# Deep-interest recommender kernel in raw Bass: use of the shared `small` PSUM bank at tile start, and the forms of waits on TensorE and VectorE

A Trainium2 kernel in raw Bass, reviewed for correctness before it was run.

## The reference

~~~python
import numpy as np
import jax
import jax.numpy as jnp
def _softmax(x, axis=-1):
    return jax.nn.softmax(x, axis=axis)
def _gelu(x):
    return jax.nn.gelu(x, approximate=True)
def _silu(x):
    return jax.nn.silu(x)
def _sigmoid(x):
    return jax.nn.sigmoid(x)
def _layernorm(x, axis=-1, eps=1e-05):
    m = jnp.mean(x, axis=axis, keepdims=True)
    v = jnp.var(x, axis=axis, keepdims=True)
    return (x - m) / jnp.sqrt(v + eps)
def _scatter_add(tgt, idx, src, axis=0):
    return tgt.at[idx].add(src)
def _segment_sum(src, seg, n):
    return jax.ops.segment_sum(src, seg, n)
kernel_name = 'mk_rec_standalone_d1_rec_r8_d6fe87'
def setup_inputs(seed: int=0):
    np.random.seed(seed)
    _w = jnp.asarray
    def _rec_inputs():
        import jax
        import jax.numpy as jnp
        _rk = jax.random.key(seed)
        r_dense_inputs = -0.00608245 + 1.00131 * jax.random.normal(jax.random.fold_in(_rk, 1), (2048, 8), jnp.float32)
        r_sparse_inputs = jnp.stack([jax.random.randint(jax.random.fold_in(jax.random.fold_in(_rk, 2), 0), (2048,), 20, 99981, jnp.int32), jax.random.randint(jax.random.fold_in(jax.random.fold_in(_rk, 2), 1), (2048,), 8, 12498, jnp.int32), jax.random.randint(jax.random.fold_in(jax.random.fold_in(_rk, 2), 2), (2048,), 23, 99994, jnp.int32)], axis=1)
        r_seq_inputs = jax.random.randint(jax.random.fold_in(_rk, 3), (2048, 40, 2), 0, 12500, jnp.int32)
        r_item_inputs = jnp.stack([jax.random.randint(jax.random.fold_in(jax.random.fold_in(_rk, 4), 0), (2048,), 9, 99996, jnp.int32), jax.random.randint(jax.random.fold_in(jax.random.fold_in(_rk, 4), 1), (2048,), 15, 99995, jnp.int32)], axis=1)
        return (r_dense_inputs, r_sparse_inputs, r_seq_inputs, r_item_inputs)
    r_dense_inputs, r_sparse_inputs, r_seq_inputs, r_item_inputs = _rec_inputs()
    def _L0_rec_setup():
        import jax, jax.numpy as jnp
        import numpy as np
        B, L, NB = (1024, 40, 2)
        V, E = (12500, 64)
        NS, ND = (3, 8)
        D = NB * E
        ALL = D + D + (ND + NS * E)
        NEG_INF = -2.0 ** 32 + 1
        BN_EPS = 0.001
        def prelu(x, alpha):
            return jnp.where(x > 0, x, alpha * x)
        key = jax.random.key(seed)
        ks = jax.random.split(key, 20)
        inp = {'dense_inputs': jax.random.normal(ks[0], (B, ND), jnp.float32), 'sparse_inputs': jax.random.randint(ks[1], (B, NS), 0, V), 'seq_inputs': jax.random.randint(ks[2], (B, L, NB), 0, V), 'item_inputs': jax.random.randint(ks[3], (B, NB), 0, V), 'emb_sparse': jax.random.uniform(ks[4], (NS, V, E), jnp.float32, -0.05, 0.05), 'emb_seq': jax.random.uniform(ks[5], (NB, V, E), jnp.float32, -0.05, 0.05), 'att_W1': jax.random.normal(ks[6], (4 * D, 80), jnp.float32) * 0.05, 'att_b1': jnp.zeros((80,), jnp.float32), 'att_W2': jax.random.normal(ks[7], (80, 40), jnp.float32) * 0.05, 'att_b2': jnp.zeros((40,), jnp.float32), 'att_Wf': jax.random.normal(ks[8], (40, 1), jnp.float32) * 0.05, 'att_bf': jnp.zeros((1,), jnp.float32), 'bn_gamma': jnp.ones((ALL,), jnp.float32), 'bn_beta': jnp.zeros((ALL,), jnp.float32), 'bn_mean': jnp.zeros((ALL,), jnp.float32), 'bn_var': jnp.ones((ALL,), jnp.float32), 'ffn_W1': jax.random.normal(ks[9], (ALL, 80), jnp.float32) * 0.05, 'ffn_b1': jnp.zeros((80,), jnp.float32), 'ffn_a1': jnp.full((80,), 0.25, jnp.float32), 'ffn_W2': jax.random.normal(ks[10], (80, 40), jnp.float32) * 0.05, 'ffn_b2': jnp.zeros((40,), jnp.float32), 'ffn_a2': jnp.full((40,), 0.25, jnp.float32), 'out_W': jax.random.normal(ks[11], (40, 1), jnp.float32) * 0.05, 'out_b': jnp.zeros((1,), jnp.float32)}
        return inp
    _L0_rec_all = _L0_rec_setup()
    _L0_rec_in = {k: v for k, v in _L0_rec_all.items() if k in ('emb_sparse', 'emb_seq', 'att_W1', 'att_b1', 'att_W2', 'att_b2', 'att_Wf', 'att_bf', 'bn_gamma', 'bn_beta', 'bn_mean', 'bn_var', 'ffn_W1', 'ffn_b1', 'ffn_a1', 'ffn_W2', 'ffn_b2', 'ffn_a2', 'out_W', 'out_b')}
    del _L0_rec_all
    return {'r_dense_inputs': r_dense_inputs, 'r_sparse_inputs': r_sparse_inputs, 'r_seq_inputs': r_seq_inputs, 'r_item_inputs': r_item_inputs, 'L0_rec_emb_sparse': _L0_rec_in['emb_sparse'], 'L0_rec_emb_seq': _L0_rec_in['emb_seq'], 'L0_rec_att_W1': _L0_rec_in['att_W1'], 'L0_rec_att_b1': _L0_rec_in['att_b1'], 'L0_rec_att_W2': _L0_rec_in['att_W2'], 'L0_rec_att_b2': _L0_rec_in['att_b2'], 'L0_rec_att_Wf': _L0_rec_in['att_Wf'], 'L0_rec_att_bf': _L0_rec_in['att_bf'], 'L0_rec_bn_gamma': _L0_rec_in['bn_gamma'], 'L0_rec_bn_beta': _L0_rec_in['bn_beta'], 'L0_rec_bn_mean': _L0_rec_in['bn_mean'], 'L0_rec_bn_var': _L0_rec_in['bn_var'], 'L0_rec_ffn_W1': _L0_rec_in['ffn_W1'], 'L0_rec_ffn_b1': _L0_rec_in['ffn_b1'], 'L0_rec_ffn_a1': _L0_rec_in['ffn_a1'], 'L0_rec_ffn_W2': _L0_rec_in['ffn_W2'], 'L0_rec_ffn_b2': _L0_rec_in['ffn_b2'], 'L0_rec_ffn_a2': _L0_rec_in['ffn_a2'], 'L0_rec_out_W': _L0_rec_in['out_W'], 'L0_rec_out_b': _L0_rec_in['out_b']}
def reference(r_dense_inputs, r_sparse_inputs, r_seq_inputs, r_item_inputs, L0_rec_emb_sparse, L0_rec_emb_seq, L0_rec_att_W1, L0_rec_att_b1, L0_rec_att_W2, L0_rec_att_b2, L0_rec_att_Wf, L0_rec_att_bf, L0_rec_bn_gamma, L0_rec_bn_beta, L0_rec_bn_mean, L0_rec_bn_var, L0_rec_ffn_W1, L0_rec_ffn_b1, L0_rec_ffn_a1, L0_rec_ffn_W2, L0_rec_ffn_b2, L0_rec_ffn_a2, L0_rec_out_W, L0_rec_out_b):
    import jax
    import jax.numpy as jnp
    def _L0_rec_ref(dense_inputs, sparse_inputs, seq_inputs, item_inputs, emb_sparse, emb_seq, att_W1, att_b1, att_W2, att_b2, att_Wf, att_bf, bn_gamma, bn_beta, bn_mean, bn_var, ffn_W1, ffn_b1, ffn_a1, ffn_W2, ffn_b2, ffn_a2, out_W, out_b):
        import jax, jax.numpy as jnp
        import numpy as np
        B, L, NB = (1024, 40, 2)
        V, E = (12500, 64)
        NS, ND = (3, 8)
        D = NB * E
        ALL = D + D + (ND + NS * E)
        NEG_INF = -2.0 ** 32 + 1
        BN_EPS = 0.001
        def prelu(x, alpha):
            return jnp.where(x > 0, x, alpha * x)
        mask = seq_inputs[:, :, 0] != 0
        other_info = jnp.concatenate([dense_inputs] + [emb_sparse[i][sparse_inputs[:, i]] for i in range(NS)], axis=-1)
        seq_embed = jnp.concatenate([emb_seq[i][seq_inputs[:, :, i]] for i in range(NB)], axis=-1)
        item_embed = jnp.concatenate([emb_seq[i][item_inputs[:, i]] for i in range(NB)], axis=-1)
        q = jnp.broadcast_to(item_embed[:, None, :], seq_embed.shape)
        info = jnp.concatenate([q, seq_embed, q - seq_embed, q * seq_embed], axis=-1)
        h = jax.nn.sigmoid(info @ att_W1 + att_b1)
        h = jax.nn.sigmoid(h @ att_W2 + att_b2)
        logits = (h @ att_Wf + att_bf)[..., 0]
        logits = jnp.where(mask, logits, NEG_INF)
        att = jax.nn.softmax(logits, axis=-1)
        user_info = jnp.einsum('bl,bld->bd', att, seq_embed)
        info_all = jnp.concatenate([user_info, item_embed, other_info], axis=-1)
        info_all = bn_gamma * (info_all - bn_mean) * jax.lax.rsqrt(bn_var + BN_EPS) + bn_beta
        info_all = prelu(info_all @ ffn_W1 + ffn_b1, ffn_a1)
        info_all = prelu(info_all @ ffn_W2 + ffn_b2, ffn_a2)
        return jax.nn.sigmoid(info_all @ out_W + out_b)
    y = _L0_rec_ref(r_dense_inputs, r_sparse_inputs, r_seq_inputs, r_item_inputs, L0_rec_emb_sparse, L0_rec_emb_seq, L0_rec_att_W1, L0_rec_att_b1, L0_rec_att_W2, L0_rec_att_b2, L0_rec_att_Wf, L0_rec_att_bf, L0_rec_bn_gamma, L0_rec_bn_beta, L0_rec_bn_mean, L0_rec_bn_var, L0_rec_ffn_W1, L0_rec_ffn_b1, L0_rec_ffn_a1, L0_rec_ffn_W2, L0_rec_ffn_b2, L0_rec_ffn_a2, L0_rec_out_W, L0_rec_out_b)
    return y
_drawn_inputs = setup_inputs
def setup_inputs(seed=0):
    import zlib
    import numpy as np
    out = dict(_drawn_inputs(seed))
    spreads = {'L0_rec_att_b1': (0.0, 2.0),
     'L0_rec_att_b2': (0.0, 2.0),
     'L0_rec_bn_gamma': (1.0, 0.6),
     'L0_rec_bn_beta': (0.0, 0.8),
     'L0_rec_bn_mean': (0.0, 0.8),
     'L0_rec_bn_var': (1.0, 0.6),
     'L0_rec_ffn_b1': (0.0, 2.0),
     'L0_rec_ffn_a1': (0.25, 0.6),
     'L0_rec_ffn_b2': (0.0, 2.0),
     'L0_rec_ffn_a2': (0.25, 0.6)}
    factors = {'r_dense_inputs': 8.0,
     'L0_rec_emb_sparse': 8.0,
     'L0_rec_emb_seq': 8.0,
     'L0_rec_att_W1': 64.0,
     'L0_rec_att_W2': 64.0,
     'L0_rec_att_Wf': 64.0,
     'L0_rec_ffn_W1': 8.0,
     'L0_rec_ffn_W2': 6.857}
    for name, (base, spread) in spreads.items():
        noise = np.random.default_rng([zlib.crc32(name.encode()), seed]).standard_normal(out[name].shape)
        drawn = base * np.exp(spread * noise) if base else spread * noise
        out[name] = jnp.asarray(drawn.astype(out[name].dtype))
    for name, factor in factors.items():
        out[name] = (out[name] * factor).astype(out[name].dtype)
    return out
~~~

## The kernel before

This version failed with a data race:

~~~text
PsumBankConflict: PSUM bank conflict (core 0): PE WRITE(small) and the earlier Activation READ(small) both use PSUM bank 6, partitions 0-31, and nothing orders them: the earlier instruction is Activation instruction #3 and engine PE is only synchronized with Activation instructions through #2. Two engines may not access one 2048-byte PSUM bank within the same 32-partition quadrant at the same time, reads included and whether or not their bytes overlap (here partitions 0-127 on Activation and 0-79 on PE): the bank is one single-ported RAM per partition and the hardware does not arbitrate. On trn2 the NEFF runs to completion and NRT reports TRAINIUM_NC_ERROR_TYPE_PSUM_COLLISION (NRT_EXEC_COMPLETED_WITH_ERR, code 1004), a colliding read can return corrupted data and a colliding Activation or DVE write is mostly dropped; measured for every pairing of a PE write, an Activation read or write and a DVE read or write in one block, clean across quadrants and across banks. Order the two with a semaphore wait, or put them on different banks. (neuron-cc's scheduler fences such pairs, in a pass concourse does not run; Tile serializes the accesses to each PSUM bank.)
Prior Instruction I-1171 : ACT Activation out=[dt.float32@x_set+128:[[640, 128], [1, 128]]] in=[dt.float32@small_set:[[512, 128], [1, 128]], dt.float32@bn_shift_set+1:[[5, 128], [1, 1]], dt.float32@bn_scale_set+1:[[5, 128], [1, 1]], 0] func=ActivationFunctionType.Identity 
[cut]
~~~

~~~python
from contextlib import ExitStack
import concourse.bass as bass
from concourse import mybir
F32 = mybir.dt.float32
I32 = mybir.dt.int32
ALU = mybir.AluOpType
ACT = mybir.ActivationFunctionType
AX = mybir.AxisListType
P = 128
MASKED = -2.0 ** 32 + 1
BN_EPS = 0.001
def build(nc, dense, sparse, seq, item, emb_sparse, emb_seq, att_w1, att_b1, att_w2, att_b2, att_wf, att_bf,
          bn_gamma, bn_beta, bn_mean, bn_var, ffn_w1, ffn_b1, ffn_a1, ffn_w2, ffn_b2, ffn_a2, out_w, out_b, out):
    ROWS, L, NB = seq.shape
    V, E = emb_seq.shape[1:]
    NS, ND = sparse.shape[1], dense.shape[1]
    D = NB * E
    A1, A2 = att_w2.shape
    H1, H2 = ffn_w2.shape
    TILES = ROWS // P
    PAIRS = TILES // 2
    G = 4
    GROUPS = L // G
    N = G * P
    SEQ, NI = L * NB, L * NB + NB
    NX = NI + NS
    UP = 64
    assert D == P and A2 <= UP and GROUPS == 10 and TILES % 2 == 0
    seq_table = emb_seq.rearrange("n v e -> (n v) e")
    sparse_table = emb_sparse.rearrange("n v e -> (n v) e")
    USER, ITEM, DENSE = (0, D), (D, D), (2 * D, ND)
    SPARSE_A, SPARSE_B = (2 * D + ND, 2 * E), (2 * D + ND + 2 * E, (NS - 2) * E)
    CHUNKS = [USER, ITEM, DENSE, SPARSE_A, SPARSE_B]
    ctx = ExitStack()
    with ctx:
        def sb(name, shape, dt=F32):
            return ctx.enter_context(nc.sbuf_tensor(name, shape, dt))
        def ps(name):
            return ctx.enter_context(nc.psum_tensor(name, [P, 512], F32))
        def sem(name):
            return ctx.enter_context(nc.semaphore(name))
        raw = sb("raw", [P, TILES + 1, NX], I32)
        wrap = sb("wrap", [P, NX])
        table_start = sb("table_start", [P, NX])
        idx = [sb(f"idx{h}", [P, NX], I32) for h in range(2)]
        masked = [sb(f"masked{h}", [P, L], I32) for h in range(2)]
        masked_logit = sb("masked_logit", [P, L])
        hist = sb("hist", [P, 2, L * D])
        items = sb("items", [P, 2, D])
        sparse_rows = sb("sparse_rows", [P, 2, NS * E])
        dense_rows = sb("dense_rows", [P, TILES, ND])
        dense_now = sb("dense_now", [P, ND])
        ident = sb("ident", [P, P])
        w1_raw = sb("w1_raw", [P, 4, A1])
        w1_item = sb("w1_item", [P, A1])
        w1_hist = sb("w1_hist", [P, A1])
        w1_prod = w1_raw[:, 3, :]
        b1 = sb("b1", [A1, 1])
        w2 = sb("w2", [A1, UP])
        b2 = sb("b2", [P, 1])
        wf = sb("wf", [P, 2])
        bf = sb("bf", [P, 1])
        fw1 = sb("fw1", [P, len(CHUNKS), H1])
        fb1 = sb("fb1", [H1, 1])
        fa1 = sb("fa1", [H1, 1])
        fw2 = sb("fw2", [H1, H2])
        fb2 = sb("fb2", [H2, 1])
        fa2 = sb("fa2", [H2, 1])
        ow = sb("ow", [H2, 1])
        ob = sb("ob", [1, 1])
        bn = sb("bn", [P, 4, len(CHUNKS)])
        bn_x = sb("bn_x", [P, 3, len(CHUNKS)])
        std = sb("std", [P, len(CHUNKS)])
        eps = sb("eps", [P, 1])
        bn_scale = sb("bn_scale", [P, len(CHUNKS)])
        bn_shift = sb("bn_shift", [P, len(CHUNKS)])
        hist_t = sb("hist_t", [P, 2, N])
        prod_t = sb("prod_t", [P, 2, N])
        hidden1 = sb("hidden1", [A1, 2, N])
        hidden2 = sb("hidden2", [P, N // 2])
        item_t = sb("item_t", [P, P])
        item_part = sb("item_part", [A1, P])
        logit = sb("logit", [P, L])
        neg_max = sb("neg_max", [P, 1])
        weight = sb("weight", [P, L])
        total = sb("total", [P, 1])
        inv_total = sb("inv_total", [P, 1])
        odd_sum = sb("odd_sum", [P, D])
        user = sb("user", [P, D])
        x = sb("x", [P, len(CHUNKS), P])
        z1 = sb("z1", [H1, P])
        n1 = sb("n1", [H1, P])
        y1 = sb("y1", [H1, P])
        z2 = sb("z2", [H2, P])
        n2 = sb("n2", [H2, P])
        y2 = sb("y2", [H2, P])
        score = sb("score", [1, ROWS])
        turned = [ps(f"turned{s}") for s in range(2)]
        pre1 = [ps(f"pre1{s}") for s in range(2)]
        pre2 = ps("pre2")
        logits = ps("logits")
        small = ps("small")
        sums = ps("sums")
        even_acc, odd_acc = sums[:, 0:D], sums[:, D:2 * D]
        idx_loaded = sem("idx_loaded")
        idx_rest_loaded = sem("idx_rest_loaded")
        att_weights_loaded = sem("att_weights_loaded")
        ffn_weights_loaded = sem("ffn_weights_loaded")
        stored = sem("stored")
        padded = sem("padded")
        dense_ready = sem("dense_ready")
        ident_zeroed = sem("ident_zeroed")
        ident_ready = sem("ident_ready")
        w1_ready = sem("w1_ready")
        bn_step = sem("bn_step")
        bn_ready = sem("bn_ready")
        std_ready = sem("std_ready")
        idx_ready = sem("idx_ready")
        idx_step = sem("idx_step")
        items_landed = [sem(f"items_landed{h}") for h in range(2)]
        sparse_landed = [sem(f"sparse_landed{h}") for h in range(2)]
        group_landed = [sem(f"group_landed{s}") for s in range(2)]
        group_ready = sem("group_ready")
        tile_consumed = sem("tile_consumed")
        group_turned = sem("group_turned")
        group_copied = sem("group_copied")
        product_ready = sem("product_ready")
        layer1_done = sem("layer1_done")
        item_added = sem("item_added")
        hidden1_ready = sem("hidden1_ready")
        layer2_done = sem("layer2_done")
        hidden2_ready = sem("hidden2_ready")
        item_turned = sem("item_turned")
        item_copied = sem("item_copied")
        item_part_done = sem("item_part_done")
        item_part_ready = sem("item_part_ready")
        logits_done = sem("logits_done")
        softmax_step = sem("softmax_step")
        max_ready = sem("max_ready")
        weights_ready = sem("weights_ready")
        sum_step = sem("sum_step")
        user_step = sem("user_step")
        user_ready = sem("user_ready")
        side_turned = sem("side_turned")
        side_copied = sem("side_copied")
        user_turned = sem("user_turned")
        user_copied = sem("user_copied")
        ffn1_done = sem("ffn1_done")
        z1_ready = sem("z1_ready")
        n1_ready = sem("n1_ready")
        y1_ready = sem("y1_ready")
        ffn2_done = sem("ffn2_done")
        z2_ready = sem("z2_ready")
        n2_ready = sem("n2_ready")
        y2_ready = sem("y2_ready")
        score_done = sem("score_done")
        score_ready = sem("score_ready")
        def wait(eng, semaphore, count):
            eng.wait_ge(semaphore, count)
            eng.nop(nofuse=True)
        block = ctx.enter_context(nc.Block())
        @block.sync
        def _(sp):
            seq_t = seq.rearrange("(t p) l n -> p t (l n)", p=P)
            item_tiles = item.rearrange("(t p) n -> p t n", p=P)
            sparse_tiles = sparse.rearrange("(t p) n -> p t n", p=P)
            with nc.allow_non_contiguous_dma(reason="short index rows and vectors by partition"):
                sp.dma_start(raw[:, 0, 0:SEQ], seq_t[:, 0, :]).then_inc(idx_loaded, 16)
                sp.dma_start(raw[:, 0, SEQ:NI], item_tiles[:, 0, :]).then_inc(idx_loaded, 16)
                sp.dma_start(raw[:, 0, NI:NX], sparse_tiles[:, 0, :]).then_inc(idx_loaded, 16)
                sp.dma_start(w1_raw[:, :, :], att_w1.rearrange("(c p) n -> p c n", p=P)).then_inc(att_weights_loaded, 16)
                sp.dma_start(b1[:, :], att_b1.rearrange("(p o) -> p o", o=1)).then_inc(att_weights_loaded, 16)
                sp.wait_ge(padded, 1)
                sp.dma_start(w2[:, 0:A2], att_w2).then_inc(att_weights_loaded, 16)
                for half in range(2):
                    rows = slice(UP * half, UP * half + A2)
                    sp.dma_start(b2[rows, :], att_b2.rearrange("(p o) -> p o", o=1)).then_inc(att_weights_loaded, 16)
                    sp.dma_start(wf[rows, half:half + 1], att_wf).then_inc(att_weights_loaded, 16)
                sp.dma_start(bf[:, :], att_bf.rearrange("(p o) -> p o", o=1).broadcast_to([P, 1]))\
                    .then_inc(att_weights_loaded, 16)
                sp.dma_start(raw[:, 1:TILES, 0:SEQ], seq_t[:, 1:TILES, :]).then_inc(idx_rest_loaded, 16)
                sp.dma_start(raw[:, 1:TILES, SEQ:NI], item_tiles[:, 1:TILES, :]).then_inc(idx_rest_loaded, 16)
                sp.dma_start(raw[:, 1:TILES, NI:NX], sparse_tiles[:, 1:TILES, :]).then_inc(idx_rest_loaded, 16)
                sp.dma_start(dense_rows[:, :, :], dense.rearrange("(t p) n -> p t n", p=P)).then_inc(ffn_weights_loaded, 16)
                for c, (first, k) in enumerate(CHUNKS):
                    sp.dma_start(fw1[0:k, c, :], ffn_w1[first:first + k, :]).then_inc(ffn_weights_loaded, 16)
                    for v, vector in enumerate((bn_gamma, bn_beta, bn_mean, bn_var)):
                        sp.dma_start(bn[0:k, v, c:c + 1], vector[first:first + k].rearrange("(p o) -> p o", o=1))\
                            .then_inc(ffn_weights_loaded, 16)
                for tile, vector in ((fb1, ffn_b1), (fa1, ffn_a1), (fb2, ffn_b2), (fa2, ffn_a2), (ob, out_b)):
                    sp.dma_start(tile[:, :], vector.rearrange("(p o) -> p o", o=1)).then_inc(ffn_weights_loaded, 16)
                sp.dma_start(fw2[:, :], ffn_w2).then_inc(ffn_weights_loaded, 16)
                sp.dma_start(ow[:, :], out_w).then_inc(ffn_weights_loaded, 16)
            sp.wait_ge(score_ready, TILES)
            sp.dma_start(out.rearrange("r o -> o r"), score[:, :]).then_inc(stored, 16)
            sp.wait_ge(stored, 16)
        ATT_LOADS = 16 * 8
        FFN_LOADS = 16 * (1 + 5 * len(CHUNKS) + 7)
        @block.gpsimd
        def _(gp):
            gp.memset(ident[:, :], 0.0).then_inc(ident_zeroed, 1)
            gp.wait_ge(ident_zeroed, 1)
            gp.affine_select(out=ident[:, :], in_=ident[:, :], compare_op=ALU.not_equal, fill=1.0, base=0,
                             pattern=[[-1, P]], channel_multiplier=1).then_inc(ident_ready, 1)
            def gather(rows, table, index, landed):
                gp.indirect_dma_start(rows, None, table, bass.IndirectOffsetOnAxis(ap=index, axis=0)).then_inc(landed, 16)
            with gp.Fori(0, PAIRS) as pair:
                for half in range(2):
                    tile = pair * 2 + half
                    wait(gp, idx_ready, tile + 1)
                    wait(gp, tile_consumed, tile + 1)
                    for n in range(NB):
                        gather(items[:, half, n * E:(n + 1) * E], seq_table, idx[half][:, SEQ + n:SEQ + n + 1],
                               items_landed[half])
                    for g in range(GROUPS):
                        for k in range(G * NB):
                            if g > 0 and k == 6:
                                gp.wait_ge(group_landed[(g - 1) % 2], 16 * G * NB * (tile * (GROUPS // 2) + (g - 1) // 2 + 1))
                                gp.nop(nofuse=True).then_inc(group_ready, 1)
                            c = g * G * NB + k
                            gather(hist[:, half, c * E:(c + 1) * E], seq_table, idx[half][:, c:c + 1], group_landed[g % 2])
                    for n in range(NS):
                        gather(sparse_rows[:, half, n * E:(n + 1) * E], sparse_table, idx[half][:, NI + n:NI + n + 1],
                               sparse_landed[half])
                    gp.wait_ge(group_landed[(GROUPS - 1) % 2], 16 * G * NB * (tile + 1) * (GROUPS // 2))
                    gp.nop(nofuse=True).then_inc(group_ready, 1)
        @block.tensor
        def _(pe):
            pe.sem_inc(tile_consumed, 2)
            pe.wait_ge(ident_ready, 1)
            pe.wait_ge(att_weights_loaded, ATT_LOADS)
            pe.wait_ge(w1_ready, 1)
            with pe.Fori(0, PAIRS) as pair:
                for half in range(2):
                    tile = pair * 2 + half
                    base = tile * GROUPS
                    def turn_group(g):
                        pe.wait_ge(group_ready, base + (g + 1))
                        for j in range(G):
                            step = g * G + j
                            last = nc.tensor.transpose(turned[g % 2][:, j * P:(j + 1) * P],
                                                       hist[:, half, step * D:(step + 1) * D], ident[:, :])
                        last.then_inc(group_turned, 1)
                    def layer1(g):
                        pe.wait_ge(group_copied, base + (g + 1))
                        nc.tensor.matmul(pre1[g % 2][0:A1, :], w1_hist[:, :], hist_t[:, g % 2, :], start=True, stop=False)
                        pe.wait_ge(product_ready, base + (g + 1))
                        nc.tensor.matmul(pre1[g % 2][0:A1, :], w1_prod, prod_t[:, g % 2, :], start=False, stop=True)\
                            .then_inc(layer1_done, 1)
                    def layer2(g):
                        pe.wait_ge(hidden1_ready, base + (g + 1))
                        for k in range(2):
                            last = nc.tensor.matmul(pre2[UP * k:UP * (k + 1), 0:N // 2], w2[:, :],
                                                    hidden1[:, g % 2, k * N // 2:(k + 1) * N // 2], start=True, stop=True)
                        last.then_inc(layer2_done, 1)
                    def logits_of(g):
                        pe.wait_ge(hidden2_ready, base + (g + 1))
                        for j in range(2):
                            last = nc.tensor.matmul(logits[:, g * G + 2 * j:g * G + 2 * j + 2],
                                                    hidden2[:, j * P:(j + 1) * P], wf[:, :], start=True, stop=True)
                        return last
                    pe.wait_ge(items_landed[half], 16 * NB * (pair + 1))
                    nc.tensor.transpose(small[:, 0:P], items[:, half, :], ident[:, :]).then_inc(item_turned, 1)
                    pe.wait_ge(item_copied, tile + 1)
                    nc.tensor.matmul(small[0:A1, P:2 * P], w1_item[:, :], item_t[:, :], start=True, stop=True)\
                        .then_inc(item_part_done, 1)
                    turn_group(0)
                    for g in range(GROUPS):
                        if g + 1 < GROUPS:
                            turn_group(g + 1)
                        layer1(g)
                        if g >= 2:
                            logits_of(g - 2)
                        if g >= 1:
                            layer2(g - 1)
                    logits_of(GROUPS - 2)
                    layer2(GROUPS - 1)
                    logits_of(GROUPS - 1).then_inc(logits_done, 1)
                    pe.wait_ge(ffn_weights_loaded, FFN_LOADS)
                    pe.wait_ge(item_part_ready, tile + 1)
                    pe.wait_ge(sparse_landed[half], 16 * NS * (pair + 1))
                    nc.tensor.transpose(small[:, 0:P], sparse_rows[:, half, 0:2 * E], ident[:, :])
                    nc.tensor.transpose(small[0:SPARSE_B[1], P:2 * P], sparse_rows[:, half, 2 * E:NS * E], ident[:, :])
                    pe.wait_ge(dense_ready, tile + 1)
                    nc.tensor.transpose(small[0:ND, 2 * P:3 * P], dense_now[:, :], ident[:, :])\
                        .then_inc(side_turned, 1)
                    pe.wait_ge(side_copied, tile + 1)
                    pe.wait_ge(user_ready, tile + 1)
                    nc.tensor.transpose(small[:, 3 * P:4 * P], user[:, :], ident[:, :]).then_inc(user_turned, 1)
                    pe.wait_ge(user_copied, tile + 1)
                    pe.sem_inc(tile_consumed, 1)
                    for c, (_, k) in enumerate(CHUNKS):
                        last = nc.tensor.matmul(small[0:H1, 0:P], fw1[0:k, c, :], x[0:k, c, :], start=(c == 0),
                                                stop=(c == len(CHUNKS) - 1))
                    last.then_inc(ffn1_done, 1)
                    pe.wait_ge(y1_ready, tile + 1)
                    nc.tensor.matmul(small[0:H2, 0:P], fw2[:, :], y1[:, :], start=True, stop=True).then_inc(ffn2_done, 1)
                    pe.wait_ge(y2_ready, tile + 1)
                    nc.tensor.matmul(small[0:1, 0:P], ow[:, :], y2[:, :], start=True, stop=True).then_inc(score_done, 1)
                    pe.wait_ge(score_ready, tile + 1)
        @block.scalar
        def _(act):
            act.wait_ge(ffn_weights_loaded, FFN_LOADS)
            act.wait_ge(padded, 1)
            nc.scalar.activation(std[:, :], bn[:, 3, :], ACT.Sqrt, bias=eps[:, :]).then_inc(std_ready, 1)
            act.wait_ge(bn_ready, 1)
            def normalised(c, region):
                k = CHUNKS[c][1]
                return nc.scalar.activation(x[0:k, c, :], region, ACT.Identity, scale=bn_scale[0:k, c:c + 1],
                                            bias=bn_shift[0:k, c:c + 1])
            with act.Fori(0, PAIRS) as pair:
                for half in range(2):
                    tile = pair * 2 + half
                    base = tile * GROUPS
                    def copy_group(g, slot):
                        act.wait_ge(group_turned, base + (g + 1))
                        nc.scalar.copy(hist_t[:, slot, :], turned[slot][:, :]).then_inc(group_copied, 1)
                    def sigmoid1(g, slot):
                        act.wait_ge(item_added, base + (g + 1))
                        nc.scalar.activation(hidden1[:, slot, :], pre1[slot][0:A1, :], ACT.Sigmoid).then_inc(hidden1_ready, 1)
                    def sigmoid2(g):
                        act.wait_ge(layer2_done, base + (g + 1))
                        nc.scalar.activation(hidden2[:, :], pre2[:, 0:N // 2], ACT.Sigmoid, bias=b2[:, :])\
                            .then_inc(hidden2_ready, 1)
                    act.wait_ge(item_turned, tile + 1)
                    nc.scalar.copy(item_t[:, :], small[:, 0:P]).then_inc(item_copied, 1)
                    normalised(1, small[:, 0:P])
                    act.wait_ge(item_part_done, tile + 1)
                    nc.scalar.activation(item_part[:, :], small[0:A1, P:2 * P], ACT.Identity, bias=b1[:, :])\
                        .then_inc(item_part_ready, 1)
                    copy_group(0, 0)
                    copy_group(1, 1)
                    sigmoid1(0, 0)
                    copy_group(2, 0)
                    sigmoid1(1, 1)
                    with act.Fori(0, (GROUPS - 4) // 2) as step:
                        for s in range(2):
                            g = step * 2 + (2 + s)
                            sigmoid2(g - 2)
                            copy_group(g + 1, 1 - s)
                            sigmoid1(g, s)
                    sigmoid2(GROUPS - 4)
                    copy_group(GROUPS - 1, 1)
                    sigmoid1(GROUPS - 2, 0)
                    sigmoid2(GROUPS - 3)
                    sigmoid1(GROUPS - 1, 1)
                    sigmoid2(GROUPS - 2)
                    sigmoid2(GROUPS - 1)
                    act.wait_ge(max_ready, tile + 1)
                    nc.scalar.activation(weight[:, :], logit[:, :], ACT.Exp, bias=neg_max[:, :], accum_out=total[:, :])\
                        .then_inc(weights_ready, 1)
                    act.wait_ge(side_turned, tile + 1)
                    normalised(3, small[:, 0:P])
                    normalised(4, small[0:SPARSE_B[1], P:2 * P])
                    normalised(2, small[0:ND, 2 * P:3 * P]).then_inc(side_copied, 1)
                    act.wait_ge(user_turned, tile + 1)
                    normalised(0, small[:, 3 * P:4 * P]).then_inc(user_copied, 1)
                    act.wait_ge(ffn1_done, tile + 1)
                    nc.scalar.activation(z1[:, :], small[0:H1, 0:P], ACT.Identity, bias=fb1[:, :]).then_inc(z1_ready, 1)
                    act.wait_ge(ffn2_done, tile + 1)
                    nc.scalar.activation(z2[:, :], small[0:H2, 0:P], ACT.Identity, bias=fb2[:, :]).then_inc(z2_ready, 1)
                    wait(act, score_done, tile + 1)
                    nc.scalar.activation(score[:, bass.ds(tile * P, P)], small[0:1, 0:P], ACT.Sigmoid, bias=ob[:, :])\
                        .then_inc(score_ready, 1)
        @block.vector
        def _(dve):
            nc.vector.memset(w2[:, :], 0.0)
            nc.vector.memset(b2[:, :], 0.0)
            nc.vector.memset(wf[:, :], 0.0)
            nc.vector.memset(bn[:, :, :], 1.0)
            nc.vector.memset(raw[:, TILES, :], 0)
            nc.vector.memset(masked_logit[:, :], MASKED)
            nc.vector.memset(eps[:, :], BN_EPS)
            for n in range(NB):
                nc.vector.memset(table_start[:, n:NI:NB], float(n * V))
            for n in range(NS):
                last = nc.vector.memset(table_start[:, NI + n:NI + n + 1], float(n * V))
            last.then_inc(padded, 1)
            dve.wait_ge(padded, 1)
            def row_numbers(tile, half):
                before = tile * 3
                nc.vector.tensor_scalar(wrap[:, :], raw[:, tile, :], 0.0, float(V), ALU.is_lt, ALU.mult).then_inc(idx_step, 1)
                dve.wait_ge(idx_step, before + 1)
                nc.vector.tensor_tensor(wrap[:, :], wrap[:, :], raw[:, tile, :], ALU.add).then_inc(idx_step, 1)
                dve.wait_ge(idx_step, before + 2)
                nc.vector.tensor_scalar(wrap[:, :], wrap[:, :], 0.0, float(V - 1), ALU.max, ALU.min).then_inc(idx_step, 1)
                dve.wait_ge(idx_step, before + 3)
                nc.vector.tensor_tensor(idx[half][:, :], wrap[:, :], table_start[:, :], ALU.add).then_inc(idx_ready, 1)
                nc.vector.tensor_scalar(masked[half][:, :].rearrange("p (g j k) -> p g j k", j=2, k=2),
                                        raw[:, tile, 0:SEQ:NB].rearrange("p (g k j) -> p g j k", k=2, j=2),
                                        0.0, None, ALU.is_equal)
            dve.wait_ge(idx_loaded, 48)
            row_numbers(0, 0)
            dve.wait_ge(att_weights_loaded, ATT_LOADS)
            nc.vector.tensor_tensor(w1_item[:, :], w1_raw[:, 0, :], w1_raw[:, 2, :], ALU.add)
            nc.vector.tensor_tensor(w1_hist[:, :], w1_raw[:, 1, :], w1_raw[:, 2, :], ALU.subtract).then_inc(w1_ready, 1)
            v, r, t = (bn_x[:, i, :] for i in range(3))
            steps = [0]
            def settled(instruction):
                steps[0] += 1
                instruction.then_inc(bn_step, 1)
                dve.wait_ge(bn_step, steps[0])
            dve.wait_ge(ffn_weights_loaded, FFN_LOADS)
            settled(nc.vector.tensor_scalar(v, bn[:, 3, :], BN_EPS, None, ALU.add))
            dve.wait_ge(std_ready, 1)
            settled(nc.vector.reciprocal(r, std[:, :]))
            settled(nc.vector.tensor_tensor(t, r, r, ALU.mult))
            settled(nc.vector.tensor_tensor(t, t, v, ALU.mult))
            settled(nc.vector.tensor_scalar(t, t, -0.5, 1.5, ALU.mult, ALU.add))
            settled(nc.vector.tensor_tensor(r, r, t, ALU.mult))
            settled(nc.vector.tensor_tensor(bn_scale[:, :], bn[:, 0, :], r, ALU.mult))
            settled(nc.vector.tensor_tensor(t, bn[:, 2, :], bn_scale[:, :], ALU.mult))
            nc.vector.tensor_tensor(bn_shift[:, :], bn[:, 1, :], t, ALU.subtract).then_inc(bn_ready, 1)
            dve.wait_ge(idx_rest_loaded, 48)
            with dve.Fori(0, PAIRS) as pair:
                for half in range(2):
                    tile = pair * 2 + half
                    base = tile * GROUPS
                    def product(g, slot):
                        dve.wait_ge(group_copied, base + (g + 1))
                        nc.vector.tensor_tensor(prod_t[:, slot, :].rearrange("p (l b) -> p l b", b=P),
                                                turned[slot][:, :].rearrange("p (l b) -> p l b", b=P),
                                                item_t[:, :].unsqueeze(1).broadcast_to([P, G, P]), ALU.mult)\
                            .then_inc(product_ready, 1)
                    def add_item(g, slot):
                        dve.wait_ge(layer1_done, base + (g + 1))
                        columns = pre1[slot][0:A1, :].rearrange("p (l b) -> p l b", b=P)
                        nc.vector.tensor_tensor(columns, columns, item_part[:, :].unsqueeze(1).broadcast_to([A1, G, P]),
                                                ALU.add).then_inc(item_added, 1)
                    row_numbers(tile + 1, 1 - half)
                    nc.vector.tensor_copy(dense_now[:, :], dense_rows[:, tile, :]).then_inc(dense_ready, 1)
                    wait(dve, item_copied, tile + 1)
                    product(0, 0)
                    product(1, 1)
                    wait(dve, item_part_ready, tile + 1)
                    add_item(0, 0)
                    product(2, 0)
                    add_item(1, 1)
                    with dve.Fori(0, (GROUPS - 4) // 2) as step:
                        for s in range(2):
                            g = step * 2 + (2 + s)
                            product(g + 1, 1 - s)
                            add_item(g, s)
                    product(GROUPS - 1, 1)
                    add_item(GROUPS - 2, 0)
                    add_item(GROUPS - 1, 1)
                    dve.wait_ge(logits_done, tile + 1)
                    nc.vector.tensor_scalar(logit[:, :], logits[:, 0:L], bf[:, :], None, ALU.add).then_inc(softmax_step, 1)
                    dve.wait_ge(softmax_step, tile * 2 + 1)
                    nc.vector.copy_predicated(logit[:, :], masked[half][:, :], masked_logit[:, :]).then_inc(softmax_step, 1)
                    dve.wait_ge(softmax_step, tile * 2 + 2)
                    nc.vector.tensor_reduce(neg_max[:, :], logit[:, :], AX.X, ALU.max, negate=True).then_inc(max_ready, 1)
                    wait(dve, weights_ready, tile + 1)
                    nc.vector.reciprocal(inv_total[:, :], total[:, :])
                    before = tile * L
                    def add_step(g, k):
                        row = hist[:, half, bass.ds((g * G + k) * D, D)]
                        by = weight[:, bass.ds(g * G + (k // 2 + 2 * (k % 2)), 1)]
                        acc = odd_acc if k % 2 else even_acc
                        if isinstance(g, int) and g == 0 and k < 2:
                            nc.vector.tensor_scalar(acc, row, by, None, ALU.mult).then_inc(sum_step, 1)
                        else:
                            dve.wait_ge(sum_step, before + (g * G + (k - 1)))
                            nc.vector.scalar_tensor_tensor(acc, row, by, acc, ALU.mult, ALU.add).then_inc(sum_step, 1)
                    for k in range(G):
                        add_step(0, k)
                    with dve.Fori(1, GROUPS) as g:
                        for k in range(G):
                            add_step(g, k)
                    dve.wait_ge(sum_step, before + L)
                    nc.vector.tensor_scalar(odd_sum[:, :], odd_acc, inv_total[:, :], None, ALU.mult).then_inc(user_step, 1)
                    dve.wait_ge(user_step, tile + 1)
                    nc.vector.scalar_tensor_tensor(user[:, :], even_acc, inv_total[:, :], odd_sum[:, :], ALU.mult, ALU.add)\
                        .then_inc(user_ready, 1)
                    dve.wait_ge(z1_ready, tile + 1)
                    nc.vector.tensor_scalar(n1[:, :], z1[:, :], 0.0, fa1[:, :], ALU.min, ALU.mult).then_inc(n1_ready, 1)
                    dve.wait_ge(n1_ready, tile + 1)
                    nc.vector.scalar_tensor_tensor(y1[:, :], z1[:, :], 0.0, n1[:, :], ALU.max, ALU.add).then_inc(y1_ready, 1)
                    dve.wait_ge(z2_ready, tile + 1)
                    nc.vector.tensor_scalar(n2[:, :], z2[:, :], 0.0, fa2[:, :], ALU.min, ALU.mult).then_inc(n2_ready, 1)
                    dve.wait_ge(n2_ready, tile + 1)
                    nc.vector.scalar_tensor_tensor(y2[:, :], z2[:, :], 0.0, n2[:, :], ALU.max, ALU.add).then_inc(y2_ready, 1)
INPUTS = ["r_dense_inputs", "r_sparse_inputs", "r_seq_inputs", "r_item_inputs", "L0_rec_emb_sparse", "L0_rec_emb_seq",
          "L0_rec_att_W1", "L0_rec_att_b1", "L0_rec_att_W2", "L0_rec_att_b2", "L0_rec_att_Wf", "L0_rec_att_bf",
          "L0_rec_bn_gamma", "L0_rec_bn_beta", "L0_rec_bn_mean", "L0_rec_bn_var", "L0_rec_ffn_W1", "L0_rec_ffn_b1",
          "L0_rec_ffn_a1", "L0_rec_ffn_W2", "L0_rec_ffn_b2", "L0_rec_ffn_a2", "L0_rec_out_W", "L0_rec_out_b"]
def kernel(**inputs):
    import numpy as _np
    import concourse.bacc as _bacc
    from concourse import mybir as _mybir
    from concourse.bass_utils import run_bass_kernel_spmd as _run
    nc = _bacc.Bacc("TRN2", target_bir_lowering=False, num_devices=1)
    arrays, args = {}, []
    for name in INPUTS:
        a = _np.ascontiguousarray(inputs[name])
        arrays[f"in_{name}_dram"] = a
        args.append(nc.dram_tensor(f"in_{name}_dram", a.shape, _mybir.dt.from_np(a.dtype), kind="ExternalInput").ap())
    rows = inputs["r_dense_inputs"].shape[0]
    args.append(nc.dram_tensor("out_0_dram", (rows, 1), _mybir.dt.float32, kind="ExternalOutput").ap())
    build(nc, *args)
    r = _run(nc, [arrays], core_ids=[0])
    return r.results[0]["out_0_dram"]
~~~

## The change

The kernel scores 2048 rows in 16 tiles of 128. It gathers history, item and sparse embeddings, runs a two-layer attention MLP over 40 history steps, applies softmax pooling, and finishes with a normalised three-layer network. Engines run their own loops and meet only through monotonic semaphores. This revision makes ScalarE finish both reads of the transposed item before it raises `item_copied`, so TensorE may then write the same bank. It also turns two waits into separate wait-plus-nop pairs.

~~~diff
--- before.py
+++ after.py
@@ -294,9 +294,9 @@
                                                 stop=(c == len(CHUNKS) - 1))
                     last.then_inc(ffn1_done, 1)
                     pe.wait_ge(y1_ready, tile + 1)
                     nc.tensor.matmul(small[0:H2, 0:P], fw2[:, :], y1[:, :], start=True, stop=True).then_inc(ffn2_done, 1)
-                    pe.wait_ge(y2_ready, tile + 1)
+                    wait(pe, y2_ready, tile + 1)
                     nc.tensor.matmul(small[0:1, 0:P], ow[:, :], y2[:, :], start=True, stop=True).then_inc(score_done, 1)
                     pe.wait_ge(score_ready, tile + 1)
         @block.scalar
         def _(act):
@@ -322,10 +322,10 @@
                         act.wait_ge(layer2_done, base + (g + 1))
                         nc.scalar.activation(hidden2[:, :], pre2[:, 0:N // 2], ACT.Sigmoid, bias=b2[:, :])\
                             .then_inc(hidden2_ready, 1)
                     act.wait_ge(item_turned, tile + 1)
+                    normalised(1, small[:, 0:P])
                     nc.scalar.copy(item_t[:, :], small[:, 0:P]).then_inc(item_copied, 1)
-                    normalised(1, small[:, 0:P])
                     act.wait_ge(item_part_done, tile + 1)
                     nc.scalar.activation(item_part[:, :], small[0:A1, P:2 * P], ACT.Identity, bias=b1[:, :])\
                         .then_inc(item_part_ready, 1)
                     copy_group(0, 0)
@@ -445,9 +445,9 @@
                     add_item(GROUPS - 2, 0)
                     add_item(GROUPS - 1, 1)
                     dve.wait_ge(logits_done, tile + 1)
                     nc.vector.tensor_scalar(logit[:, :], logits[:, 0:L], bf[:, :], None, ALU.add).then_inc(softmax_step, 1)
-                    dve.wait_ge(softmax_step, tile * 2 + 1)
+                    wait(dve, softmax_step, tile * 2 + 1)
                     nc.vector.copy_predicated(logit[:, :], masked[half][:, :], masked_logit[:, :]).then_inc(softmax_step, 1)
                     dve.wait_ge(softmax_step, tile * 2 + 2)
                     nc.vector.tensor_reduce(neg_max[:, :], logit[:, :], AX.X, ALU.max, negate=True).then_inc(max_ready, 1)
                     wait(dve, weights_ready, tile + 1)
~~~

## The check

The check is the build for the chip, then a run in the instruction-level simulator with its race detector on. The run must end, and the outputs must be finite and agree with the reference within bounds. The ways it can end:

A. it passes
B. a data race: two accesses to the same memory (SBUF, PSUM or DRAM) that nothing orders, a PSUM bank conflict among them
C. a semaphore race: a wait that different increments can meet, or an increment or clear that is not ordered with a wait and can change what the wait sees
D. deadlock or hang: instructions wait on each other for ever, whether the build finds the cycle, the simulator stops, or the run times out
E. NaN or inf turns up in an output or on the way
F. wrong values: finite, but they differ from the reference by more than the check allows
G. a read of memory that was never written or still holds another tile's data, or an access out of bounds
H. the build refuses the kernel: no space, an operand or instruction that the hardware rules do not allow, or a check of the builder such as low-precision accumulation
I. the chip stops the program with an error

## The review, before the run

**The `small` bank (bank 6).** TensorE writes it and ScalarE reads it.
- ScalarE now runs `normalised(1, small[:, 0:P])` first, then `nc.scalar.copy(item_t[:, :], small[:, 0:P]).then_inc(item_copied, 1)`. Completion of the copy covers both reads, so the reported pair is ordered before the `item_part` matmul.
- `item_part_ready` guards the sparse and dense transposes.
- `side_copied` sits on `normalised(2, ...)`, the last of three reads, and guards the user transpose.
- `user_copied` guards the first FFN matmul.
- `z1_ready` reaches TensorE through `y1_ready`, and `z2_ready` through `y2_ready`.
- `pe.wait_ge(score_ready, tile + 1)` closes the tile. No access is left open.

**The moved write of `x[:, 1, :]`.** Its last reader is the previous tile's FFN matmul, and ScalarE has waited for `ffn1_done`. Safe.

**The other banks.**
- `turned[s]`: ScalarE copies, and VectorE multiplies only after `group_copied`. `turn_group(g+1)` follows `layer1(g-1)`, which waited for `product_ready` of g-1. Safe.
- `pre1[s]`: the order is TensorE, `layer1_done`, VectorE, `item_added`, ScalarE, `hidden1_ready`. `layer1(g)` follows `layer2(g-2)`, which took that last wait. Safe.
- `pre2`: `layer2(g-1)` follows `logits_of(g-2)`, which waited for `hidden2_ready`. Safe.
- `logits`: read after `logits_done`; the next tile's writes come after `user_ready`. Safe.
- `sums` belongs to VectorE alone. That makes eight banks.

**SBUF reuse.**
- `hist`, `items`, `sparse_rows`: tile t needs `tile_consumed` at t+1. With the initial 2, that means tiles through t-2 have signalled. The signal follows `user_ready` and `user_copied`, so both TensorE and VectorE reads are over.
- `idx[1-half]` is rewritten after VectorE passed `z2_ready` of the previous tile. TensorE had by then seen every item, history and sparse gather of that tile land.
- `hist_t`, `prod_t`, `hidden1`, `hidden2`: each writer's wait traces back to a TensorE instruction issued after the last reader.
- `item_t`, `item_part`, `y1`, `y2`, `user`, `weight`: closed through the next tile's chain.

**Counts.**
- Attention loads are 8 DMAs, and `ATT_LOADS` is 128. FFN loads are 1 + 25 + 7 = 33, as `FFN_LOADS` states.
- Each parity of `group_landed` receives 5 groups of 8 DMAs per tile, and no later DMA on that semaphore is in flight at its wait.
- `group_ready` gets 9 + 1 per tile.
- `product`, `add_item`, `sigmoid1` and `sigmoid2` each cover groups 0 to 9 once.
- `softmax_step` gets 2 per tile, `idx_step` 3 and `sum_step` 40. Each accumulator step waits for its own predecessor two steps back.

**Deadlock.** The staggered orders were walked for groups 0 to 3 and 7 to 9. Each ScalarE `sigmoid2(g)` needs a `layer2(g)` that TensorE issues without needing that result. No cycle was found.

**The two new nops.** `wait` keeps the threshold and the engine, so order is unchanged. The same helper already serves GpSimd, ScalarE and VectorE.

**Uninitialised reads.** `w2`, `b2`, `wf` and `bn` are filled before their partial loads, which wait for `padded`. `raw[:, TILES, :]` is zeroed for the extra `row_numbers(TILES, 0)` call.

**Layout and numerics.** Logit columns come out as steps 0, 2, 1, 3. The mask rearrangement and `k // 2 + 2 * (k % 2)` agree with that. Row numbers stay far below 2^24, where the Trainium skill's VectorE page says integers are exact. No VectorE instruction takes two PSUM tensor inputs, as the skill's PSUM page demands. The split of W1 and the Newton step for the inverse square root are algebraically right. Large weights saturate the sigmoids without making infinities in stored data.

**Least trust.** The `small` bank deserves the least, since seven phases share it and several orderings are transitive through VectorE. The previous run stopped in its first phases, so the later ones are supported by reading only.

A 0.81, B 0.07, C 0.02, D 0.02, E 0.01, F 0.03, G 0.01, H 0.02, I 0.01.

Forecast: A.

## The result

The version passed the check.

## Why

**The reported pair is now ordered.** The failing run named a TensorE write of `small` on partitions 0-79 against Activation instruction #3, with TensorE synchronised only through #2. In the old code's first trip, ScalarE issues the `Sqrt`, then `nc.scalar.copy(item_t[:, :], small[:, 0:P])`, then `normalised(1, small[:, 0:P])`. The message's `x_set+128` and `bn_scale_set+1` fit chunk 1, so #3 is that last read.

`item_copied` sat on the copy, and the next TensorE instruction after its wait writes `small[0:A1, P:2 * P]`, which is 80 partitions of the same bank. Different columns gave no protection.

`normalised(1, ...)` now comes first and the copy with `.then_inc(item_copied, 1)` second. ScalarE works in order, so `pe.wait_ge(item_copied, tile + 1)` covers both reads. Swapping the two lines back should restore the failure shown (not run with the two `wait(...)` edits in place).

**The other phases of `small`.** Each semaphore sits on the last read of its phase.
- `item_part_ready` precedes the side transposes.
- `side_copied` is on `normalised(2, ...)`, the third of three reads, and precedes the user transpose. Put on `normalised(3, ...)`, it would leave two reads open, the same fault again (not run).
- `user_copied` precedes the first FFN matmul.
- `z1_ready` and `z2_ready` reach TensorE through `y1_ready` and `y2_ready`.
- `pe.wait_ge(score_ready, tile + 1)` precedes the next tile's item transpose.

**The moved write of `x`.** `normalised(1, ...)` rewrites `x[:, 1, :]`, which the previous tile's FFN matmuls read. ScalarE has already passed `act.wait_ge(ffn1_done, tile + 1)` for that tile.

**Double-buffered banks.** `turn_group(g + 1)` comes after `layer1(g - 1)`, which waited for `product_ready`. VectorE's read of that `turned` slot is therefore over, and so is ScalarE's copy, which `group_copied` covers. Without the product wait, the transpose could collide with VectorE (not run).

**Gathers.** `tile_consumed` starts at 2 and GpSimd waits for `tile + 1`, so tile t starts only after tile t-2 has signalled. `sem_inc(tile_consumed, 1)` follows the waits on `user_ready` and `user_copied`, so the reads of `hist`, `items` and `sparse_rows` are over. `group_ready` rises on a nop, but only after GpSimd has waited for the full DMA count.

**Numbers.** Item indices and two of the three sparse columns reach nearly 100,000 against 12,500 rows. The step `0.0, float(V - 1), ALU.max, ALU.min` clamps them before `table_start` is added. Without it a gather would leave its table (not run). Logit columns stand as steps 0, 2, 1, 3, and both the mask rearrangement and `k // 2 + 2 * (k % 2)` follow that order. Zeroed padding in `w2`, `b2` and `wf` keeps rows 40-63 and 104-127 of `hidden2` finite and without effect.

**What is not settled.** The earlier run stopped at the first conflict, so it says nothing about what followed. The two `wait(...)` edits keep engine, semaphore and threshold. No run shown has the swap without them, so whether the pass needed them is open.

## On a chip

The Trainium skill's page on activation LUTs gives `exp` up to 165 ULP and `sqrt` up to 58, measured on trn2 for inputs in [1,2), and the single Newton step corrects only the inverse square root. The bank ordering rests on semaphores in the code and not on timing, so it should carry over. No chip run is shown.

## The review in hindsight

The forecast was right. The deciding step was "Completion of the copy covers both reads, so the reported pair is ordered before the `item_part` matmul", followed by a walk through every later phase of the same bank. It also caught that the moved instruction writes `x[:, 1, :]` and closed that with `ffn1_done`.

There are two real gaps. Under layout and numerics it said that row numbers stay below 2^24, but it did not mention that the raw item indices and two of the sparse columns run far past `V`, so correctness depends on the clamp in `row_numbers`. It also counted `group_ready` without noting that the increment rides on a nop, which is sound only because a wait for the full DMA count stands directly before it. Neither gap touched the outcome.

"Order is unchanged" for the two new nops is right. It did not ask whether those edits were needed, and the runs shown do not answer that.

## What to carry to other kernels

When one semaphore releases a PSUM bank for writing, put the increment on the last access to that bank, read or write, by the signalling engine, and list every access in the phase, those of other engines included. Disjoint columns do not help, because the conflict is per bank and 32-partition quadrant. After moving an instruction across an increment, check its output buffer as well as its input. A run that stopped at a first conflict says nothing about the phases after it, so walk those by reading.
